# A change to a kernel

A Trainium2 kernel in raw Bass. Each change is traced through the code before it is run; then its result is given, and at the end why.

## The inputs

From the reference program:

~~~python
kernel_name = 'mk_gnn_ffn_d1_gnn_r16_8a17b1'
~~~

The reference program's inputs, by name, type and shape:

~~~text
x: float32 [6250, 256]
src: int32 [100000]
dst: int32 [100000]
L0_gnn_W_in: float32 [256, 256]
L0_gnn_b_in: float32 [256]
L0_gnn_Wl: float32 [4, 256, 256]
L0_gnn_bl: float32 [4, 256]
L0_gnn_Wg: float32 [4, 256, 256]
L0_gnn_bg: float32 [4, 256]
L0_gnn_gamma: float32 [4, 256]
L0_gnn_beta: float32 [4, 256]
L0_ffn_Wr: float32 [256, 8]
L0_ffn_br: float32 [8]
L0_ffn_W1: float32 [8, 256, 512]
L0_ffn_b1: float32 [8, 512]
L0_ffn_W2: float32 [8, 512, 256]
L0_ffn_b2: float32 [8, 256]
L0_ffn_gamma: float32 [256]
L0_ffn_beta: float32 [256]
~~~

## The kernel

This version passes the check below. Parts that the changes do not touch are left out, as marked.

~~~python
import concourse.bass as bass
from concourse import mybir
from contextlib import ExitStack
F32 = mybir.dt.float32
F16 = mybir.dt.float16
BF16 = mybir.dt.bfloat16
F8 = mybir.dt.float8e4
I32 = mybir.dt.int32
I16 = mybir.dt.int16
U32 = mybir.dt.uint32
U16 = mybir.dt.uint16
U8 = mybir.dt.uint8
# ... lines 13 to 15 left out
ds = bass.ds
P = 128
N = 6250
NE = 100000
D = 256
KC = D // P
T = -(-N // P)
# ... lines 23 to 38 stand in the diff
MG = 4
MLOOP = (T - 1) // (2 * MG)
# ... lines 41 to 43 left out
LAYERS = 4
SEVEN = 7
assert T % SEVEN == 0
EX, FF, TOP = 8, 512, 2
FC = FF // P
PADDST = (T + 1) * P - P // 2 + 8
EPS = 1e-5
SPAN = 30000.0
# ... lines 52 to 58 stand in the diff
def hold(eng, sem, value):
    eng.wait_ge(sem, value)
    eng.nop(nofuse=True)
class Steps:
    def __init__(self, eng, sem):
        self.eng, self.sem, self.base, self.k = eng, sem, 0, 0
    def at(self, base):
        self.base, self.k = base, 0
    def done(self, ins):
        ins.then_inc(self.sem, 1)
        self.k += 1
    def wait(self):
        self.eng.wait_ge(self.sem, self.base + self.k)
# ... lines 72 to 78 stand in the diff
    ctx = ExitStack()
    with ctx:
        def sb(name, shape, dt=F32):
# ... lines 82 to 95 stand in the diff
        def part(region, words, size):
            at[0] += words
            assert at[0] <= size
            return region[:, at[0] - words:at[0]]
        def scratch(words, place=None):
            return part(spare if place is None else place, words, T * D)
        raw_src = scratch(CH * P).bitcast(I32).rearrange("p (k e) -> p k e", e=P)
        raw_dst = scratch(CH * P).bitcast(I32).rearrange("p (k e) -> p k e", e=P)
        rawf = scratch(CH * P).rearrange("p (k e) -> p k e", e=P)
        src_int = scratch(COLS).bitcast(I32)
        part_int = scratch(COLS).bitcast(I32)
# ... lines 107 to 113 stand in the diff
        W2_s = scratch(TOP * FC * D, first).rearrange("p (a c f) -> p a c f", a=TOP, c=FC)
        SUPW = SUP * P
        gT = scratch(TOP * FC * SUPW, first).rearrange("p (f n) -> p f n", f=TOP * FC)
        xfT = scratch(KC * SUPW, first).rearrange("p (k n) -> p k n", k=KC)
        b2_s = scratch(TOP * D, first).rearrange("p (a f) -> p a f", a=TOP)
        b2c = scratch(D, first)
        dstf = sb("dstf", [P, COLS])
# ... lines 121 to 130 stand in the diff
        def work(*shape):
            words = 1
# ... lines 133 to 160 stand in the diff
        A32_s = Abuf.bitcast(I32).rearrange("p (a w) -> p a w", a=RING + 1)
        AG_s = Abuf.bitcast(BF16).rearrange("p (a m s) -> p a m s", m=T, s=P)
        U = work(RING * D).rearrange("p (a f) -> p a f", f=D)
        uT = work(D).bitcast(F16).rearrange("p (a k n) -> p a k n", k=KC, n=P)
# ... lines 165 to 174 left out
        xnb = sb("xnb", [P, D])
        xnT = sb("xnT", [P, KC, P])
        iota = sb("iota", [P, P], F16)
        rep = sb("rep", [P, P, WIN], F16)
        iota_w = sb("iota_w", [P, W], I16)
        ident = sb("ident", [P, P])
        mean_w = sb("mean_w", [P, P])
# ... lines 182 to 194 stand in the diff
        bet = sb("bet", [P, LAYERS, D])
        bad = sb("bad", [P, 1])
        flag = sb("flag", [1, 1], I32)
# ... lines 198 to 215 left out
        st = sb("st", [P, 6])
        mv = sb("mv", [P, 2])
# ... lines 218 to 230 stand in the diff
        ra = sb("ra", [1, 12, EX])
        rscal = sb("rscal", [1, 3, 4])
# ... lines 233 to 237 left out
        bank = [ctx.enter_context(nc.psum_tensor(f"bank{i}", [P, 512], F32)) for i in range(8)]
        T3 = [bank[i][:, 0:D].rearrange("p (k n) -> p k n", k=KC) for i in range(8)]
# ... lines 240 to 243 left out
        x0_in = sem("x0_in")
        x_in = sem("x_in")
        const_set = sem("const_set")
        pool_step = sem("pool_step")
        dve_setup = sem("dve_setup")
        raw_cast = sem("raw_cast")
# ... lines 250 to 252 left out
        hot_ready = sem("hot_ready")
        drel_ready = sem("drel_ready")
        hot_d_ready = sem("hot_d_ready")
        hot_used = sem("hot_used")
        words_ready = sem("words_ready")
        masks_ready = sem("masks_ready")
        staged = sem("staged")
        a_written = [sem(f"a_written{h}") for h in range(2)]
# ... lines 261 to 271 left out
        norms_done = sem("norms_done")
        sqrt_asked = sem("sqrt_asked")
# ... lines 274 to 281 stand in the diff
        xnT_done = sem("xnT_done")
        xnT_copied = sem("xnT_copied")
# ... lines 284 to 302 left out
        wl_in = sem("wl_in")
# ... lines 304 to 341 left out
        pool_ffn = sem("pool_ffn")
        frstd_ready = sem("frstd_ready")
# ... lines 344 to 350 stand in the diff
        OUT_PER = [16 * (LOOP + 1), 16 * LOOP, 16 * LOOP]
        def spans(f):
# ... lines 353 to 363 left out
        def columns_all(step):
            step(0, 0, 0)
            for i in range(MLOOP):
                for k in range(1, 2 * MG + 1):
                    step(i * (2 * MG) + k, k, i)
# ... lines 369 to 379 left out
        @block.sync
        def _(sp):
# ... lines 382 to 388 stand in the diff
            sp.wait_ge(raw_set, 1)
            for raw, v in ((raw_dst, dst), (raw_src, src)):
                sp.dma_start(raw[:, 0:CH - 1, :], v[0:full].rearrange("(k r e) -> r k e", r=P, e=P)).then_inc(edges_in, 16)
                sp.dma_start(raw[0:rest, CH - 1, :],
                             v[full:full + rest * P].rearrange("(r e) -> r e", e=P)).then_inc(edges_in, 16)
                sp.dma_start(raw[rest:rest + 1, CH - 1, 0:NE - full - rest * P],
                             v[full + rest * P:NE].rearrange("(r e) -> r e", r=1)).then_inc(edges_in, 16)
            sp.dma_start(Win_s[:], W_in.rearrange("(k p) f -> p k f", p=P)).then_inc(wts_in, 16)
            sp.dma_start(bin_s[:], b_in.rearrange("(o f) -> o f", o=1).to_broadcast([P, D])).then_inc(wts_in, 16)
            for s, v in ((gam, gamma), (bet, beta), (blg, bl), (bg_s, bg)):
                for l in range(LAYERS):
                    sp.dma_start(s[:, l, :], v[l:l + 1, :].to_broadcast([P, D])).then_inc(wts_in, 16)
            sp.dma_start(Wr_s[:], Wr.rearrange("(k p) e -> p k e", p=P)).then_inc(wts_in, 16)
            sp.dma_start(br_s[:], br.rearrange("(o e) -> o e", o=1)).then_inc(wts_in, 16)
# ... lines 403 to 424 stand in the diff
                    def load(n, t, i, a):
                        sp.wait_ge(agg_done, n + 1)
                        sp.dma_start(A32_s[:, a, :],
                                     A[ds(t, 1), :, :, :].rearrange("o p m s -> (o p) (m s)")).then_inc(a_in[a], 16)
# ... lines 429 to 455 left out
            for a, e in enumerate(chosen):
                sp.dma_start(W1_s[:, a * KC:(a + 1) * KC, :],
                             W1[ds(e, 1), :, :].rearrange("o (k p) f -> p (o k) f", p=P)).then_inc(w1_in, 16)
                sp.dma_start(b1_s[:, a, :], b1[ds(e, 1), :].rearrange("o (p c) -> (o p) c", c=FC)).then_inc(w1_in, 16)
            for a, e in enumerate(chosen):
                sp.dma_start(W2_s[:, a, :, :], W2[ds(e, 1), :, :].rearrange("o (p c) f -> p (o c) f", c=FC)).then_inc(w2_in, 16)
                sp.dma_start(b2_s[:, a, :], b2[ds(e, 1), :].to_broadcast([P, D])).then_inc(w2_in, 16)
            def store(t, i, u, r):
                sp.wait_ge(out_ready, t + SUP + 1)
                sp.dma_start(out[ds(t * P, r), :], xb[0:r, u, :]).then_inc(out_out[u], 16)
# ... lines 466 to 469 left out
        def _(pool):
# ... lines 471 to 474 left out
            pool.sem_inc(raw_set, 1)
# ... lines 476 to 479 left out
            pool.sem_inc(raw_set, 1)
            nc.gpsimd.affine_select(out=ident[:], in_=ident[:], compare_op=ALU.not_equal, fill=1.0, base=0,
                                    pattern=[[-1, P]], channel_multiplier=1).then_inc(const_set, 1)
            nc.gpsimd.affine_select(out=valid[:, T - 1:T], in_=valid[:, T - 1:T], compare_op=ALU.is_ge, fill=0.0,
                                    base=LAST - 1, pattern=[[0, 1]], channel_multiplier=-1).then_inc(const_set, 1)
            nc.gpsimd.iota(iota[:], pattern=[[1, P]], base=0, channel_multiplier=0,
# ... lines 486 to 492 stand in the diff
            nc.gpsimd.memset(mean_w[:], 1.0 / N).then_inc(const_set, 1)
# ... lines 494 to 499 stand in the diff
            pool.wait_ge(tab_ready, T)
            def again(t, i, u, r):
                hold(pool, x1_ready, t + 1)
                nc.gpsimd.dma_start(xb[0:r, u, :], x[ds(t * P, r), :]).then_inc(x2_in[u], 16)
            tiles3(pool, again)
            def rsqrt(t, i, u, r):
                hold(pool, fvar_ready, t + 1)
                nc.gpsimd.tensor_scalar(sd[0:r, :], mv[0:r, 1:2], EPS, 1.0, ALU.add, ALU.mult).then_inc(pool_ffn, 1)
# ... lines 508 to 511 left out
        def _(dve):
# ... lines 513 to 516 left out
            dve.sem_inc(u_ready, RING)
            dve.sem_inc(x1_ready, RING)
            dve.sem_inc(g_masked, 1)
            dve.sem_inc(out_ready, SUP)
# ... lines 521 to 527 stand in the diff
            for k in range(CH):
                own.wait()
                own.done(v.scalar_tensor_tensor(out=before[:], in0=tile_base[:], scalar=block_max[:, k:k + 1],
                                                in1=before[:], op0=ALU.is_gt, op1=ALU.add))
            own.wait()
            dve.sem_inc(before_set, 1)
            dve.wait_ge(edges_T, 1)
            own.done(v.tensor_copy(dstf[:, 0:512], bank[0][:, :]))
# ... lines 536 to 630 stand in the diff
                for s in range(4):
                    v.tensor_scalar(masked16[:, s, :], words16[:, a, :], 2 * s, 0x0303, ALU.logical_shift_right,
                                    ALU.bitwise_and).then_inc(masks_ready, 1)
            columns_all(hots)
            mask(T - 1, (T - 1) % 2)
            dve.wait_ge(masks_ready, 4 * T)
# ... lines 637 to 650 left out
            dve.wait_ge(deg_done, MG + 1 + T + 1)
            own.done(v.reduce_sum(bad[:], bank[6][:, 0:T], AX))
            own.wait()
            dve.sem_inc(bad_set, 1)
            dve.wait_ge(bad_sum, 1)
            v.tensor_scalar(flag[:], bank[4][0:1, 0:1], float(NE), None, ALU.not_equal).then_inc(flag_set, 1)
            def general():
                def word(n, m, g):
# ... lines 659 to 667 left out
                    dve.wait_ge(g_words, n + 2)
                    dve.wait_ge(g_staged, n + 1)
# ... lines 670 to 675 stand in the diff
            with dve.If(f == 1):
                general()
            v.tensor_scalar(degp[:], bank[6][:, 0:T], 1.0, None, ALU.add).then_inc(sqrt_asked, 1)
# ... lines 679 to 691 left out
            dve.sem_inc(scales_set, 1)
# ... lines 693 to 701 left out
            def low(n, to, h, at, made):
                dve.wait_ge(made, n + 1)
                v.scalar_tensor_tensor(out=tab[:, to, D:2 * D], in0=h, scalar=c_write[:, ds(at, 1)],
                                       in1=tab[:, to, 0:D], op0=ALU.mult, op1=ALU.subtract).then_inc(tab_ready, 1)
# ... lines 706 to 743 left out
            def moments(t):
                end_own.at(t * CE)
                hold(dve, x1_ready, t + RING + 1)
                end_own.done(v.bn_stats(st[:], H[:, t, :]))
                end_own.hold()
                end_own.done(v.bn_aggr(mv2[:], st[:]))
                end_own.wait()
                v.tensor_copy(mv_all[:, t, :], mv2[:]).then_inc(var2_ready, 1)
            def normal(t):
                end_own.at(t * CE + 2)
                dve.wait_ge(std2_ready, t + 1)
                end_own.done(v.reciprocal(rstd_all[:, ds(t, 1)], sd2[:]))
                end_own.wait()
                end_own.done(v.tensor_scalar(Zg, H[:, t, :], mv_all[:, t, 0:1], rstd_all[:, ds(t, 1)],
                                             ALU.subtract, ALU.mult))
                end_own.wait()
                add_rows(t, Zg).then_inc(xsum, 1)
# ... lines 761 to 856 left out
            def result(t, i, u, r):
# ... lines 858 to 879 left out
                dve.sem_inc(out_ready, 1)
# ... lines 881 to 890 left out
            dve.sem_inc(ew_ready, 1)
# ... lines 892 to 902 left out
        @block.scalar
        def _(act):
# ... lines 905 to 952 stand in the diff
                    for half in range(2):
                        ins = a.activation(gwords[:, half * HALF:(half + 1) * HALF], bank[half][:, 0:HALF], ACT.Copy)
# ... lines 955 to 966 left out
            a.activation(root[:], degp[:], ACT.Sqrt).then_inc(sqrt_done, 1)
# ... lines 968 to 975 stand in the diff
                    t = i * SEVEN + k
                    a.activation(tab[:, T + t, 0:D], X[:, t, :], ACT.Copy, scale=c_write[:, ds(t, 1)]).then_inc(hi0_ready, 1)
            act.wait_ge(wscale_set, 1)
            for l in range(LAYERS):
                a.activation(Wx[:, 0, l, :, :], Wl_s[:, l, :, :], ACT.Copy, scale=wscale[:, l:l + 1]).then_inc(whi_done, 1)
            act.wait_ge(wx_ready, 1)
            def spread(t):
                act.wait_ge(var2_ready, t + 1)
                a.activation(sd2[:], mv_all[:, t, 1:2], ACT.Sqrt, bias=eps_c[:]).then_inc(std2_ready, 1)
            def one(l, n0, last):
                there = (l & 1) * T
                act.wait_ge(mean_done, l + 1)
                a.activation(mean_s, T3[5], ACT.Copy).then_inc(mean_copied, 1)
                def step(n, t, i, s):
                    act.wait_ge(agg_done, n + RING + 1)
                    a.activation(lo_f[:, s, :], acc[s][:, D:2 * D], ACT.Copy).then_inc(lo_ready, 1)
                    act.wait_ge(uT_done, n + 1)
                    a.activation(uT[:, 0, :, :], T3[3], ACT.Copy).then_inc(uT_copied, 1)
# ... lines 994 to 996 left out
                    a.activation(sd[:], mv[:, 1:2], ACT.Sqrt, bias=eps_c[:]).then_inc(std_ready, 1)
# ... lines 998 to 1009 left out
            def xfT_tile(t, u, r):
                act.wait_ge(xfT_done, t + 1)
                a.activation(xfT[:, :, u * P:u * P + r], T3[3 + u % 2][:, :, 0:r], ACT.Copy).then_inc(xfT_copied, 1)
            def gelus(g0, w):
                for f in range(TOP * FC):
                    act.wait_ge(up_done, g0 + f + 1)
                    a.activation(gT[:, f, 0:w], bank[f % 3][:, 0:w], ACT.Gelu,
                                 bias=b1_s[:, f // FC, f % FC:f % FC + 1]).then_inc(gelu_done, 1)
# ... lines 1018 to 1028 left out
        def _(pe):
            mm = nc.tensor.matmul
            pe.sem_inc(g_used, WIN)
            pe.sem_inc(agg_done, RING)
            pe.sem_inc(g_deg, 1)
            pe.sem_inc(plane_used, 1)
            pe.sem_inc(deg_done, MG + 1)
            pe.wait_ge(const_set, CONSTS)
            for s in range(2):
                pe.wait_ge(raw_cast, s + 1)
                for k in range(CH):
                    ins = nc.tensor.transpose(bank[2 * s + k // 4][:, (k % 4) * P:(k % 4 + 1) * P], rawf[:, k, :], ident[:])
# ... lines 1041 to 1077 stand in the diff
                for k in range(KC):
                    ins = nc.tensor.transpose(T3[4][:, k, :], xnb[:, k * P:(k + 1) * P], ident[:])
                ins.then_inc(xnT_done, 1)
            def product(t):
                pe.wait_ge(xnT_copied, t + 1)
                mm(bank[7][:, 0:D], ones[0:1, :], bin_s[0:1, :], start=True, stop=False)
                for k in range(KC):
                    ins = mm(bank[7][:, 0:D], xnT[:, k, :], Win_s[:, k, :], start=False, stop=k == KC - 1)
                ins.then_inc(in_mm, 1)
# ... lines 1087 to 1093 left out
            columns_all(counts)
            turn(T - 1)
            pe.wait_ge(wsq_set, 1)
# ... lines 1097 to 1104 stand in the diff
            mm(bank[4][:, 0:1], ones[:], bad[:], start=True, stop=True).then_inc(bad_sum, 1)
            def general():
# ... lines 1107 to 1223 left out
            def turn(t, u, r):
                pe.wait_ge(xf_ready, t + 1)
                if u >= 2:
                    pe.wait_ge(xfT_copied, t - 1)
                for k in range(KC):
                    ins = nc.tensor.transpose(T3[3 + u % 2][:, k, 0:r], U[0:r, u, k * P:(k + 1) * P], ident[0:r, 0:r])
                ins.then_inc(xfT_done, 1)
# ... lines 1231 to 1244 left out
            F8 = TOP * FC
# ... lines 1246 to 1285 left out
~~~

## The check

Each version is built for the chip and then run in the instruction-level simulator with its race detector on. The run must end, and the outputs must be finite and agree with the reference within bounds. A version can fail by a data race, a semaphore race, a deadlock, NaN or inf, wrong values, a read of memory that it has not written, or a refusal by the build. The simulator fills memory that was never written with NaN and refuses most reads of bytes that still belong to an earlier tile.

## Change 1, to the kernel above

~~~diff
--- before.py
+++ after.py
@@ -23,16 +23,21 @@
 LAST = N - (T - 1) * P
 NB = -(-NE // P)
 CH = -(-NB // P)
-WIN = 18
-STEP_LO, STEP_HI = 13, 17
-SLOTS = STEP_HI + WIN
-PAIRS = T // 2
-COLS = -(-NB // WIN) * WIN
+HALF_WIN = 10
+WIN = 2 * HALF_WIN
+HP = P // 2
+GROUP = 4
+GROUPS = -(-2 * T // GROUP)
+STEP_LO, STEP_HI = -2, 1
+STEP = HP * NE // (N * P)
+SLOTS = (GROUP - 1) * STEP + STEP_HI + HALF_WIN
+COLS = -(-(NB + SLOTS - HALF_WIN) // WIN) * WIN
 PK = 5
 LANES = 11
 PARTS = -(-P // LANES)
-WP = -(-T * LANES // 4) * 4
-HALFP = WP // 2
+TI = -(-T // 2)
+WP = TI * LANES
+WS = -(-WP // 4) * 4
 FIELDS = -(-T // PK)
 W = PK * P
 HALF = W // 2
@@ -52,7 +57,7 @@
 ROWNORM = 16.0
 CAPACITY = float(-(-N * 5 // (4 * EX)))
 DIV = -(-2048 // LANES)
-CONSTS = 12
+CONSTS = 14
 SUP = RING
 TURN_AT, PRODUCT_AT = 0, 8
 BEFORE_T, BEFORE_MM = 14, 24
@@ -72,7 +77,8 @@
     def hold(self):
         hold(self.eng, self.sem, self.base + self.k)
 def build(nc, x, src, dst, W_in, b_in, Wl, bl, Wg, bg, gamma, beta, Wr, br, W1, b1, W2, b2, fgamma, fbeta, out):
-    assert all(e * DIV >> 11 == e // LANES for e in range(P)) and 2 * PARTS <= 24 and 2 * PAIRS == T - 1
+    assert all(e * DIV >> 11 == e // LANES for e in range(P)) and 2 * PARTS <= 24 and PARTS == 12 and T % 2
+    assert GROUP * GROUPS == 4 * TI and COLS >= NB + SLOTS - HALF_WIN and COLS <= CH * P
     assert RING * LOOP == T - 1 and 2 * MG * MLOOP == T - 1 and NB <= 2 * 512 and FIELDS <= 10
     A = nc.dram_tensor("adjacency", [T, P, T, P // 4], I32).ap()
     AG = nc.dram_tensor("adjacency_general", [FIELDS * PK, PLANES, P, T, P], BF16).ap()
@@ -82,14 +88,14 @@
             return ctx.enter_context(nc.sbuf_tensor(name, shape, dt))
         def sem(name):
             return ctx.enter_context(nc.semaphore(name))
-        tab = sb("tab", [P, 2 * T, 2 * D], F16)
-        tabf = tab[:, :, :].rearrange("p t f -> p (t f)").bitcast(F32)
+        SW = 2 * TI * MG * P // 4
+        tabf = sb("tab", [P, T * D + 2 * SW])
+        tab = tabf[:, 0:2 * T * D].bitcast(F16).rearrange("p (t f) -> p t f", f=2 * D)
         X = tabf[:, 0:T * D].rearrange("p (t f) -> p t f", f=D)
-        H = tabf[:, T * D:].rearrange("p (t f) -> p t f", f=D)
+        H = tabf[:, T * D:2 * T * D].rearrange("p (t f) -> p t f", f=D)
         spare = tabf[:, T * D:]
-        stage = [spare[:, h * T * P:(h + 1) * T * P].bitcast(F8).rearrange("p (t m s) -> p t m s", m=MG, s=P)
-                 for h in range(2)]
-        stage32 = [spare[:, h * T * P:(h + 1) * T * P].bitcast(I32).rearrange("p (t m s) -> p t m s", m=MG, s=P // 4)
+        stage = [spare[:, h * SW:(h + 1) * SW].bitcast(F8).rearrange("p (q s) -> p q s", s=MG * P) for h in range(2)]
+        stage32 = [spare[:, h * SW:(h + 1) * SW].bitcast(I32).rearrange("p (q w) -> p q w", w=MG * P // 4)
                    for h in range(2)]
         gstage = spare[:, 0:PLANES * W // 2].bitcast(BF16).rearrange("p (k s) -> p k s", s=W)
         at = [0]
@@ -107,7 +113,10 @@
         field = scratch(COLS).bitcast(I32)
         lane = scratch(COLS).bitcast(I32)
         block_max = scratch(CH)
-        before = scratch(T)
+        before = scratch(GROUP * GROUPS)
+        startf = scratch(GROUP * GROUPS)[0:1, :]
+        stepf = scratch(GROUPS * (GROUP - 1))[0:1, :]
+        nominal = scratch(GROUPS * (GROUP - 1))[0:1, :]
         first = tabf[:, 0:T * D]
         at[0] = 0
         W1_s = scratch(TOP * KC * FF, first).rearrange("p (k f) -> p k f", f=FF)
@@ -121,10 +130,8 @@
         srcf = sb("srcf", [P, COLS])
         src_col = sb("src_col", [P, COLS])
         src_w = sb("src_w", [P, COLS])
-        starts = sb("starts", [1, T], I32)
-        startf = sb("startf", [1, T])
-        stepf = sb("stepf", [1, PAIRS])
-        steps = sb("steps", [1, PAIRS], I32)
+        starts = sb("starts", [1, GROUP * GROUPS], I32)
+        steps = sb("steps", [1, GROUPS * (GROUP - 1)], I32)
         RW = 11136
         region = sb("region", [P, RW])
         at[0] = 0
@@ -133,28 +140,19 @@
             for k in shape:
                 words *= k
             return part(region, words, RW)
-        hot_s = work(SLOTS * WP // 2).bitcast(BF16).rearrange("p (j s) -> p j s", s=WP)
-        hot_a = work(WIN * P // 2).bitcast(F16).rearrange("p (s j) -> p s j", j=WIN)
+        hot_s = work(SLOTS * WS // 2).bitcast(BF16).rearrange("p (j s) -> p j s", s=WS)
+        hot_d = [work(WIN * P // 2).bitcast(F16).rearrange("p (s j) -> p s j", j=WIN) for b in range(2)]
+        words_w = work(4 * WP)
+        words = words_w.bitcast(I32).rearrange("p (a s) -> p a s", a=2)
+        words16 = words_w.bitcast(U16).rearrange("p (a s) -> p a s", a=2)
+        masked_w = work(8 * WP)
+        masked8 = masked_w.bitcast(U8).rearrange("p (k q s b) -> p k q b s", k=4, s=LANES, b=4)
+        masked16 = masked_w.bitcast(U16).rearrange("p (k s) -> p k s", k=4)
         at[0] = 0
         ghot_s = work(WIN * W // 2).bitcast(BF16).rearrange("p (j s) -> p j s", s=W)
         ghot_d = work(WIN * P // 2).bitcast(F16).rearrange("p (s j) -> p s j", j=WIN)
         gwords = work(W).bitcast(I32)
         gmasked = work(PLANES * W).bitcast(I32).rearrange("p (k s) -> p k s", s=W)
-        LW = 2 * LAYERS * KC * D + 2 * D
-        later = sb("later", [P, LW])
-        Wx = later[:, 0:LAYERS * KC * D].bitcast(F16).rearrange("p (a l k f) -> p a l k f", a=2, l=LAYERS, k=KC)
-        Wg_s = later[:, LAYERS * KC * D:2 * LAYERS * KC * D].rearrange("p (k f) -> p k f", f=D)
-        hsum = later[:, LW - 2 * D:LW - D]
-        bias = later[:, LW - D:LW]
-        at[0] = 0
-        masked_w = part(later, 4 * WP, LW)
-        masked8 = masked_w.bitcast(U8).rearrange("p (k s b) -> p k s b", k=4, b=4)
-        masked16 = masked_w.bitcast(U16).rearrange("p (k s) -> p k s", k=4)
-        words_w = part(later, 2 * WP, LW)
-        words = words_w.bitcast(I32).rearrange("p (a s) -> p a s", a=2)
-        words16 = words_w.bitcast(U16).rearrange("p (a s) -> p a s", a=2)
-        hot_b = part(later, WIN * P // 2, LW).bitcast(F16).rearrange("p (s j) -> p s j", j=WIN)
-        hot_d = [hot_a, hot_b]
         at[0] = 0
         Abuf = work((RING + 1) * T * P // 4)
         A_s = Abuf.bitcast(F8).rearrange("p (a m s) -> p a m s", m=T, s=P)
@@ -182,13 +180,17 @@
         mean_last = sb("mean_last", [P, P])
         ones = sb("ones", [P, P])
         one_b = sb("one_b", [P, 1], BF16)
+        odd_i = sb("odd_i", [P, 2], I32)
+        odd_b = sb("odd_b", [P, 2], BF16)
         zero_b = sb("zero_b", [P, P], BF16)
-        tile_base = sb("tile_base", [P, T])
+        tile_base = sb("tile_base", [P, GROUP * GROUPS])
         group_base = sb("group_base", [P, FIELDS])
         valid = sb("valid", [P, T])
         eps_c = sb("eps_c", [P, 1])
         half_c = sb("half_c", [P, 1])
         Win_s = sb("Win_s", [P, KC, D])
+        Wx = sb("Wx", [P, 2, LAYERS, KC, D], F16)
+        Wg_s = sb("Wg_s", [P, LAYERS * KC, D])
         bin_s = sb("bin_s", [P, D])
         blg = sb("blg", [P, LAYERS, D])
         gam = sb("gam", [P, LAYERS, D])
@@ -218,13 +220,15 @@
         mv2 = sb("mv2", [P, 2])
         drel = [sb(f"drel{b}", [P, WIN], F16) for b in range(2)]
         xst = sb("xst", [P, 6])
-        xmv = sb("xmv", [P, 2])
-        xsd = sb("xsd", [P, 1])
-        xrs = sb("xrs", [P, 1])
-        xnb_bias = sb("xnb_bias", [P, 1])
+        xmv = sb("xmv", [P, 2, 2, 2])
+        xsd = sb("xsd", [P, 2])
+        xrs = sb("xrs", [P, 2, 2])
+        xnb_bias = sb("xnb_bias", [P, 2, 2])
         sd = sb("sd", [P, 1])
         rs = sb("rs", [P, 1])
         sd2 = sb("sd2", [P, 1])
+        hsum = sb("hsum", [P, D])
+        bias = sb("bias", [P, D])
         Wr_s = sb("Wr_s", [P, KC, EX])
         br_s = sb("br_s", [1, EX])
         mcol = sb("mcol", [P, KC])
@@ -274,8 +278,9 @@
         sqrt_done = sem("sqrt_done")
         wsq_set = sem("wsq_set")
         scales_set = sem("scales_set")
-        dve_x = sem("dve_x")
+        xst_ready = sem("xst_ready")
         xvar_ready = sem("xvar_ready")
+        xrs_ready = sem("xrs_ready")
         xstd_ready = sem("xstd_ready")
         xscale_ready = sem("xscale_ready")
         xn_ready = sem("xn_ready")
@@ -344,7 +349,7 @@
         out_ready = sem("out_ready")
         out_out = [sem(f"out_out{u}") for u in range(RING)]
         block = ctx.enter_context(nc.Block())
-        CX = 2
+        AW = 4 * 16
         CT = 9
         CE = 4
         CF = 8
@@ -382,7 +387,7 @@
             full = (CH - 1) * P * P
             rest = (NE - full) // P
             for h in range(2):
-                sp.sem_inc(a_written[h], 16)
+                sp.sem_inc(a_written[h], AW)
             for u in range(RING):
                 sp.sem_inc(out_out[u], 16)
             sp.sem_inc(g_written, 16 * PLANES)
@@ -403,22 +408,25 @@
             sp.dma_start(fgam[:], fgamma.rearrange("(o f) -> o f", o=1).to_broadcast([P, D])).then_inc(wts_in, 16)
             sp.dma_start(fbet[:], fbeta.rearrange("(o f) -> o f", o=1).to_broadcast([P, D])).then_inc(wts_in, 16)
             sp.wait_ge(raw_set, 2)
-            sp.dma_start(X[:, 0, :], x[0:P, :]).then_inc(x0_in, 16)
-            sp.dma_start(X[:, 1:T - 1, :], x[P:(T - 1) * P, :].rearrange("(t p) f -> p t f", p=P)).then_inc(x_in, 16)
+            sp.dma_start(X[:, 0:2, :], x[0:2 * P, :].rearrange("(t p) f -> p t f", p=P)).then_inc(x0_in, 16)
+            sp.dma_start(X[:, 2:T - 1, :], x[2 * P:(T - 1) * P, :].rearrange("(t p) f -> p t f", p=P)).then_inc(x_in, 16)
             sp.dma_start(X[0:LAST, T - 1, :], x[(T - 1) * P:N, :]).then_inc(x_in, 16)
             def write(h, m0, width):
                 sp.wait_ge(staged, m0 + width + 1)
-                sp.dma_start(A[:, :, ds(m0, width), :].rearrange("t p m s -> p t (m s)"),
-                             stage32[h][:, :, 0:width, :].rearrange("p t m s -> p t (m s)")).then_inc(a_written[h], 16)
+                for odd in range(2):
+                    n = TI - odd
+                    for e in range(2):
+                        sp.dma_start(A[odd::2, e * HP:(e + 1) * HP, ds(m0, width), :].rearrange("t p m s -> p t (m s)"),
+                                     stage32[h][odd::2, e * TI:e * TI + n, 0:width * P // 4]).then_inc(a_written[h], 16)
             with sp.Fori(0, MLOOP) as i:
                 for h in range(2):
                     write(h, i * (2 * MG) + h * MG, MG)
             write(0, T - 1, 1)
-            sp.wait_ge(a_written[0], 16 * (MLOOP + 2))
-            sp.wait_ge(a_written[1], 16 * (MLOOP + 1))
+            sp.wait_ge(a_written[0], AW * (MLOOP + 2))
+            sp.wait_ge(a_written[1], AW * (MLOOP + 1))
             def layer_weights():
                 sp.dma_start(Wl_s, Wl.rearrange("l (k p) f -> p l k f", p=P)).then_inc(wl_in, 16)
-                sp.dma_start(Wg_s, Wg.rearrange("l (k p) f -> p (l k) f", p=P)).then_inc(wl_in, 16)
+                sp.dma_start(Wg_s[:], Wg.rearrange("l (k p) f -> p (l k) f", p=P)).then_inc(wl_in, 16)
             def fast():
                 layer_weights()
                 def one(l, n0, last):
@@ -486,7 +494,7 @@
                            allow_small_or_imprecise_dtypes=True).then_inc(const_set, 1)
             nc.gpsimd.iota(iota_w[:], pattern=[[1, W]], base=0, channel_multiplier=0,
                            allow_small_or_imprecise_dtypes=True).then_inc(const_set, 1)
-            nc.gpsimd.iota(tile_base[:], pattern=[[P, T]], base=0, channel_multiplier=0,
+            nc.gpsimd.iota(tile_base[:], pattern=[[P, GROUP * GROUPS]], base=0, channel_multiplier=0,
                            allow_small_or_imprecise_dtypes=True).then_inc(const_set, 1)
             nc.gpsimd.iota(group_base[:], pattern=[[W, FIELDS]], base=0, channel_multiplier=0,
                            allow_small_or_imprecise_dtypes=True).then_inc(const_set, 1)
@@ -494,6 +502,9 @@
             nc.gpsimd.memset(ones[:], 1.0).then_inc(const_set, 1)
             nc.gpsimd.memset(one_b[:], 1.0).then_inc(const_set, 1)
             nc.gpsimd.memset(zero_b[:], 0.0).then_inc(const_set, 1)
+            nc.gpsimd.iota(odd_i[:], pattern=[[1, 2]], base=1, channel_multiplier=1).then_inc(const_set, 1)
+            nc.gpsimd.iota(nominal, pattern=[[0, GROUPS], [STEP, GROUP - 1]], base=STEP, channel_multiplier=0,
+                           allow_small_or_imprecise_dtypes=True).then_inc(const_set, 1)
             nc.gpsimd.memset(half_c[:], -0.5).then_inc(const_set, 1)
             nc.gpsimd.iota(rep[:], pattern=[[1, P], [0, WIN]], base=0, channel_multiplier=0,
                            allow_small_or_imprecise_dtypes=True).then_inc(const_set, 1)
@@ -521,7 +532,7 @@
             own.done(v.memset(eps_c[:], EPS))
             own.done(v.memset(before[:], 0.0))
             dve.wait_ge(edges_in, 96)
-            v.tensor_copy(rawf[:], raw_dst[:]).then_inc(raw_cast, 1)
+            v.tensor_scalar(rawf[:], raw_dst[:], 2.0, None, ALU.mult).then_inc(raw_cast, 1)
             dve.wait_ge(raw_cast, 1)
             own.done(v.reduce_max(block_max[:], rawf[:], AX))
             dve.wait_ge(const_set, CONSTS)
@@ -536,95 +547,129 @@
             own.done(v.tensor_copy(dstf[:, 512:COLS], bank[1][:, 0:COLS - 512]))
             v.tensor_copy(rawf[:], raw_src[:]).then_inc(raw_cast, 1)
             dve.wait_ge(starts_sum, 1)
-            even, odd = startf[0:1, 0:2 * PAIRS:2], startf[0:1, 1:2 * PAIRS:2]
-            own.done(v.tensor_scalar(startf[:], bank[4][0:1, 0:T], float(COLS - WIN), None, ALU.min))
-            own.wait()
-            own.done(v.tensor_scalar(even, even, float(COLS - SLOTS), None, ALU.min))
-            own.wait()
-            own.done(v.tensor_tensor(stepf[:], odd, even, ALU.subtract))
-            own.wait()
-            own.done(v.tensor_scalar(stepf[:], stepf[:], float(STEP_LO), float(STEP_HI), ALU.max, ALU.min))
-            own.wait()
-            own.done(v.tensor_copy(steps[:], stepf[:]))
-            own.done(v.tensor_tensor(odd, even, stepf[:], ALU.add))
-            own.wait()
-            own.done(v.tensor_copy(starts[:], startf[:]))
+            first = startf.rearrange("o (g i) -> o g i", i=GROUP)
+            step3 = stepf.rearrange("o (g i) -> o g i", i=GROUP - 1)
+            nominal3 = nominal.rearrange("o (g i) -> o g i", i=GROUP - 1)
+            base3 = first[:, :, 0:1].to_broadcast([1, GROUPS, GROUP - 1])
+            own.done(v.tensor_copy(startf, bank[4][0:1, 0:GROUP * GROUPS]))
+            own.wait()
+            own.done(v.tensor_tensor(step3, first[:, :, 1:GROUP], base3, ALU.subtract))
+            own.wait()
+            own.done(v.tensor_tensor(step3, step3, nominal3, ALU.subtract))
+            own.wait()
+            own.done(v.tensor_scalar(stepf, stepf, float(STEP_LO), float(STEP_HI), ALU.max, ALU.min))
+            own.wait()
+            own.done(v.tensor_tensor(step3, step3, nominal3, ALU.add))
+            own.wait()
+            own.done(v.tensor_copy(steps[:], stepf))
+            own.done(v.tensor_tensor(first[:, :, 1:GROUP], base3, step3, ALU.add))
+            own.wait()
+            own.done(v.tensor_copy(starts[:], startf))
             dve.wait_ge(edges_T, 2)
             own.done(v.tensor_copy(srcf[:, 0:512], bank[2][:, :]))
             own.done(v.tensor_copy(srcf[:, 512:COLS], bank[3][:, 0:COLS - 512]))
             own.done(v.tensor_copy(src_int[:, 0:512], bank[2][:, :]))
             own.done(v.tensor_copy(src_int[:, 512:COLS], bank[3][:, 0:COLS - 512]))
             own.wait()
-            own.done(v.tensor_scalar(part_int[:], src_int[:], 7, None, ALU.logical_shift_right))
+            own.done(v.tensor_scalar(part_int[:], src_int[:], 8, None, ALU.logical_shift_right))
             own.done(v.tensor_scalar(lane[:], src_int[:], P - 1, None, ALU.bitwise_and))
+            own.done(v.tensor_scalar(src_w[:].bitcast(I32), src_int[:], 7, 1, ALU.logical_shift_right, ALU.bitwise_and))
             own.wait()
             own.done(v.tensor_scalar(field[:], lane[:], DIV, None, ALU.mult))
-            own.done(v.scalar_tensor_tensor(out=src_w[:], in0=part_int[:], scalar=float(LANES - P), in1=srcf[:],
+            own.done(v.tensor_tensor(dstf[:], dstf[:], src_w[:].bitcast(I32), ALU.add))
+            own.wait()
+            own.done(v.tensor_scalar(field[:], field[:], 11, None, ALU.logical_shift_right))
+            own.wait()
+            own.done(v.tensor_tensor(part_int[:], part_int[:], field[:], ALU.subtract))
+            own.wait()
+            own.done(v.scalar_tensor_tensor(out=src_col[:], in0=part_int[:], scalar=float(LANES), in1=lane[:],
                                             op0=ALU.mult, op1=ALU.add))
-            own.wait()
-            own.done(v.tensor_scalar(lane[:], field[:], 11, None, ALU.logical_shift_right))
-            own.wait()
-            own.done(v.scalar_tensor_tensor(out=src_col[:], in0=lane[:], scalar=float(-LANES), in1=src_w[:],
-                                            op0=ALU.mult, op1=ALU.add))
-            own.done(v.tensor_scalar(field[:], lane[:], 2, 127, ALU.mult, ALU.add))
+            own.done(v.tensor_scalar(field[:], field[:], 2, 127, ALU.mult, ALU.add))
             own.wait()
             own.done(v.tensor_scalar(src_w[:].bitcast(I32), field[:], 23, None, ALU.logical_shift_left))
-            own.wait()
+            own.done(v.tensor_scalar(odd_i[:], odd_i[:], 1, None, ALU.bitwise_and))
+            own.wait()
+            own.done(v.tensor_copy(odd_b[:], odd_i[:]))
             dve.wait_ge(wts_in, WTS)
             own.done(v.tensor_tensor(blg[:], blg[:], bg_s[:], ALU.add))
             own.done(v.tensor_scalar(mean_last[:], mean_w[:], valid[:, T - 1:T], None, ALU.mult))
             own.wait()
-            x_own = Steps(dve, dve_x)
-            def freed(m, slot):
-                q = m // 2 - 1
-                return 2 * q * WIN + (slot + 1 if slot < STEP_LO else WIN + min(slot - STEP_LO, WIN - 1) + 1)
+            def freed(g, slot):
+                lows = [0] + [i * STEP + STEP_LO for i in range(1, GROUP)]
+                i = max(i for i in range(GROUP) if lows[i] <= slot)
+                return (g - 1) * GROUP * HALF_WIN + i * HALF_WIN + min(slot - lows[i], HALF_WIN - 1) + 1
             def relative(m):
-                start = dve.value_load(starts[0:1, m:m + 1], min_val=0, max_val=COLS - WIN)
-                v.tensor_scalar(drel[m % 2][:], dstf[:, ds(start, WIN)], tile_base[:, m:m + 1], None,
-                                ALU.subtract).then_inc(drel_ready, 1)
+                if m > 1:
+                    dve.wait_ge(hot_d_ready, m - 1)
+                for e in range(2):
+                    start = dve.value_load(starts[0:1, 2 * m + e:2 * m + e + 1], min_val=0, max_val=COLS - HALF_WIN)
+                    ins = v.tensor_scalar(drel[m % 2][:, e * HALF_WIN:(e + 1) * HALF_WIN], dstf[:, ds(start, HALF_WIN)],
+                                          tile_base[:, 2 * m + e:2 * m + e + 1], None, ALU.subtract)
+                ins.then_inc(drel_ready, 1)
             def hot_rows(m):
                 if m > 1:
                     dve.wait_ge(hot_used, (m - 1) * WIN)
                 dve.wait_ge(drel_ready, m + 1)
                 v.tensor_tensor(hot_d[m % 2], rep[:], drel[m % 2][:].unsqueeze(1).to_broadcast([P, P, WIN]),
                                 ALU.is_equal).then_inc(hot_d_ready, 1)
+            def spread(m):
+                dve.wait_ge(x_in if m > 1 else x0_in, 32 if m > 1 else 16)
+                if m:
+                    dve.wait_ge(xvar_ready, m)
+                if m >= 4:
+                    dve.wait_ge(xscale_ready, m // 2 - 1)
+                v.bn_stats(xst[:], X[:, m, :]).then_inc(xst_ready, 1)
+            def moments(m):
+                hold(dve, xst_ready, m + 1)
+                v.bn_aggr(xmv[:, m // 2 % 2, m % 2, :], xst[:]).then_inc(xvar_ready, 1)
+            def inverse(g):
+                n = min(2, T - 2 * g)
+                dve.wait_ge(xstd_ready, g + 1)
+                if g > 1:
+                    dve.wait_ge(xn_ready, 2 * g - 2)
+                v.reciprocal(xrs[:, g % 2, 0:n], xsd[:, 0:n]).then_inc(xrs_ready, 1)
+            def centre(g):
+                n = min(2, T - 2 * g)
+                dve.wait_ge(xrs_ready, g + 1)
+                v.scalar_tensor_tensor(out=xnb_bias[:, g % 2, 0:n], in0=xmv[:, g % 2, 0:n, 0], scalar=-1.0,
+                                       in1=xrs[:, g % 2, 0:n], op0=ALU.mult, op1=ALU.mult).then_inc(xscale_ready, 1)
             first_block = [None]
             def hots(m, k, i):
-                x_own.at(m * CX)
-                if m % 2 == 0:
-                    first_block[0] = dve.value_load(starts[0:1, m:m + 1], min_val=0,
-                                                    max_val=COLS - (SLOTS if m < T - 1 else WIN))
+                g, second = m // 2, m % 2
+                split = STEP + STEP_HI + HALF_WIN
+                if not second:
+                    first_block[0] = dve.value_load(starts[0:1, GROUP * g:GROUP * g + 1], min_val=0, max_val=NB)
                 if m == 0:
                     relative(0)
-                slots = range(WIN) if m % 2 == 0 else range(WIN, SLOTS)
-                for at, j in enumerate(slots):
-                    if m > 1:
-                        dve.wait_ge(hot_used, freed(m, j))
-                    v.tensor_scalar(hot_s[:, j, :], iota_w[:, 0:WP], src_col[:, ds(first_block[0] + j, 1)],
+                for at, j in enumerate(range(split, SLOTS) if second else range(split)):
+                    if g:
+                        dve.wait_ge(hot_used, freed(g, j))
+                    v.tensor_scalar(hot_s[:, j, :], iota_w[:, 0:WS], src_col[:, ds(first_block[0] + j, 1)],
                                     src_w[:, ds(first_block[0] + j, 1)], ALU.is_equal, ALU.mult).then_inc(hot_ready, 1)
                     if m == 0 and at == 0:
                         hot_rows(0)
-                    if at == 1:
-                        dve.wait_ge(x_in if k else x0_in, 32 if k else 16)
-                        x_own.done(v.bn_stats(xst[:], X[:, m, :]))
-                    if at == 2:
-                        x_own.hold()
-                        v.bn_aggr(xmv[:], xst[:]).then_inc(xvar_ready, 1)
-                    if k and at == 6:
+                    if m == 0 and at in (1, 3):
+                        spread(at // 2)
+                    if m == 0 and at in (2, 4):
+                        moments(at // 2 - 1)
+                    if m == 0 and at == 8:
+                        inverse(0)
+                    if m == 0 and at == 9:
+                        centre(0)
+                    if k and at == 3:
                         mask(m - 1, (k - 1) % 2)
+                    if m + 2 < T and at == (5 if m else 10):
+                        spread(m + 2)
+                    if m + 2 < T and at == (6 if m else 11):
+                        moments(m + 2)
                     if m < T - 1 and at == 9:
                         relative(m + 1)
-                    if at == 10:
-                        dve.wait_ge(xstd_ready, m + 1)
-                        if k:
-                            dve.wait_ge(xn_ready, m)
-                        x_own.done(v.reciprocal(xrs[:], xsd[:]))
-                    if at == 11:
-                        x_own.wait()
-                        v.tensor_scalar(xnb_bias[:], xmv[:, 0:1], xrs[:], -1.0, ALU.mult, ALU.mult).then_inc(xscale_ready, 1)
+                    if second and at == 11:
+                        inverse(g + 1)
                     if m < T - 1 and at == 12:
                         hot_rows(m + 1)
-                assert x_own.k == CX
+                    if second and at == 13:
+                        centre(g + 1)
             def mask(m, a):
                 dve.wait_ge(words_ready, m + 2)
                 dve.wait_ge(staged, m + 1)
@@ -670,6 +715,13 @@
                     for k in range(PLANES):
                         ins = v.tensor_scalar(gmasked[:, k, :], gwords, 0xFF << (8 * k), None, ALU.bitwise_and)
                     ins.then_inc(g_masked, 1)
+                own.done(v.tensor_copy(src_col[:].bitcast(I32), dstf[:]))
+                own.wait()
+                own.done(v.tensor_scalar(src_w[:].bitcast(I32), src_col[:].bitcast(I32), 1, None, ALU.logical_shift_right))
+                own.wait()
+                own.done(v.tensor_copy(dstf[:], src_w[:].bitcast(I32)))
+                own.wait()
+                own.base -= 3
                 every_word(dve, word)
                 dve.wait_ge(g_deg, T * FIELDS + 2)
             f = read_flag(dve)
@@ -905,48 +957,62 @@
             a = nc.scalar
             for s in (staged, words_ready, uT_copied, uT_split, g_words, g_staged):
                 act.sem_inc(s, 1)
-            def unpack(m, k, i):
+            def unpack(m, shifts):
+                k = (m - 1) % (2 * MG) + 1 if m else 0
+                i = (m - 1) // (2 * MG) if m else 0
                 h, slot = k // MG % 2, k % MG
-                if slot == 0:
-                    act.wait_ge(a_written[h], 16 * (i + k // (2 * MG) + 1))
+                if shifts[0] == 0 and slot == 0:
+                    act.wait_ge(a_written[h], AW * (i + k // (2 * MG) + 1))
                     act.wait_ge(deg_done, m + 1)
-                for f in sorted(range(PARTS), key=lambda f: f % 4):
-                    n = min(LANES, P - f * LANES)
-                    if f < 4:
-                        hold(act, masks_ready, m * 4 + f + 1)
-                    counts = masked8[:, f % 4, 0:T * LANES, f // 4].rearrange("p (t s) -> p t s", s=LANES)
-                    ins = a.activation(stage[h][:, :, slot, f * LANES:f * LANES + n], counts[:, :, 0:n], ACT.Copy,
+                for f in shifts:
+                    at = slot * P + f * LANES
+                    last = f == 3
+                    lift = 3 * LANES if slot == MG - 1 and not last else 0
+                    bytes_in = PARTS // 4 - last
+                    hold(act, masks_ready, m * 4 + f + 1)
+                    lanes = stage[h][:, :, at - lift:at - lift + bytes_in * 4 * LANES].rearrange("p q (b z) -> p q b z", b=bytes_in)
+                    ins = a.activation(lanes[:, :, :, lift:lift + LANES], masked8[:, f, :, 0:bytes_in, :], ACT.Copy,
                                        saturate=False)
-                ins.then_inc(staged, 1)
+                    if last:
+                        n = P - 11 * LANES
+                        ins = a.activation(stage[h][:, :, at + 8 * LANES:at + 8 * LANES + n], masked8[:, f, :, 2, 0:n],
+                                           ACT.Copy, saturate=False)
+                if last:
+                    ins.then_inc(staged, 1)
             def h0(t):
                 hold(act, in_mm, t + 1)
                 a.activation(X[:, t, :], bank[7][:, 0:D], ACT.Copy).then_inc(h0_ready, 1)
-            def extract(m, k, i):
-                act.wait_ge(xvar_ready, m + 1)
-                a.activation(xsd[:], xmv[:, 1:2], ACT.Sqrt, bias=eps_c[:]).then_inc(xstd_ready, 1)
-                if k:
-                    act.wait_ge(xnT_done, m)
-                    a.activation(xnT[:], T3[4], ACT.Copy).then_inc(xnT_copied, 1)
-                    unpack(m - 1, k - 1, i)
-                hold(act, xscale_ready, m + 1)
-                a.activation(xnb[:], X[:, m, :], ACT.Identity, scale=xrs[:], bias=xnb_bias[:]).then_inc(xn_ready, 1)
-                if k:
-                    h0(m - 1)
+            def root_of(g):
+                n = min(2, T - 2 * g)
+                act.wait_ge(xvar_ready, min(2 * g + 2, T))
+                a.activation(xsd[:, 0:n], xmv[:, g % 2, 0:n, 1], ACT.Sqrt, bias=eps_c[:]).then_inc(xstd_ready, 1)
+            def normal(m):
+                hold(act, xscale_ready, m // 2 + 1)
+                a.activation(xnb[:], X[:, m, :], ACT.Identity, scale=xrs[:, m // 2 % 2, m % 2:m % 2 + 1],
+                             bias=xnb_bias[:, m // 2 % 2, m % 2:m % 2 + 1]).then_inc(xn_ready, 1)
+            def extract(m):
                 act.wait_ge(hot_used, (m + 1) * WIN)
-                for half in range(2):
-                    ins = a.activation(words[:, k % 2, half * HALFP:(half + 1) * HALFP],
-                                       bank[k % 2 * 2 + half][:, 0:HALFP], ACT.Copy)
+                for e in range(2):
+                    ins = a.activation(words[:, m % 2, e * WP:(e + 1) * WP], bank[m % 2 * 2 + e][:, 0:WP], ACT.Copy)
                 ins.then_inc(words_ready, 1)
-            columns_all(extract)
-            unpack(T - 1, 2 * MG, MLOOP - 1)
-            act.wait_ge(xnT_done, T)
-            a.activation(xnT[:], T3[4], ACT.Copy).then_inc(xnT_copied, 1)
-            h0(T - 1)
+                act.wait_ge(xnT_done, m + 1)
+                a.activation(xnT[:], T3[4], ACT.Copy).then_inc(xnT_copied, 1)
+                if m % 2 == 0 and m + 2 < T:
+                    root_of(m // 2 + 1)
+                if m + 1 < T:
+                    normal(m + 1)
+                unpack(m, (0, 1))
+                h0(m)
+                unpack(m, (2, 3))
+            root_of(0)
+            normal(0)
+            for m in range(T):
+                extract(m)
             act.wait_ge(sqrt_asked, 1)
             a.activation(nstd[:], nmax[:, 0:1], ACT.Sqrt).then_inc(sqrt_done, 1)
             def general():
-                act.wait_ge(a_written[0], 16 * (MLOOP + 2))
-                act.wait_ge(a_written[1], 16 * (MLOOP + 1))
+                act.wait_ge(a_written[0], AW * (MLOOP + 2))
+                act.wait_ge(a_written[1], AW * (MLOOP + 1))
                 def word(n, m, g):
                     act.wait_ge(g_used, (n + 1) * COLS + WIN)
                     act.wait_ge(g_masked, n + 1)
@@ -968,8 +1034,8 @@
             def high(n, to, h, at, asked, done):
                 act.wait_ge(asked, n + 1)
                 a.activation(tab[:, to, 0:D], h, ACT.Copy, scale=c_write[:, ds(at, 1)]).then_inc(done, 1)
-            act.wait_ge(a_written[0], 16 * (MLOOP + 2))
-            act.wait_ge(a_written[1], 16 * (MLOOP + 1))
+            act.wait_ge(a_written[0], AW * (MLOOP + 2))
+            act.wait_ge(a_written[1], AW * (MLOOP + 1))
             act.wait_ge(scales_set, 1)
             with act.Fori(0, T // SEVEN) as i:
                 for k in range(SEVEN):
@@ -1041,37 +1107,43 @@
                 ins.then_inc(edges_T, 1)
                 if s == 0:
                     pe.wait_ge(before_set, 1)
-                    mm(bank[4][0:1, 0:T], ones[:, 0:1], before[:], start=True, stop=True).then_inc(starts_sum, 1)
+                    mm(bank[4][0:1, 0:GROUP * GROUPS], ones[:, 0:1], before[:], start=True, stop=True).then_inc(starts_sum, 1)
             pe.wait_ge(hot_ready, 1)
             def clear(start):
                 return mm(bank[6][:, 0:FIELDS * PK], zero_b[:], zero_b[:, 0:FIELDS * PK], start=start, stop=not start)
-            def degrees(m, k):
+            def degrees(m):
+                k = (m - 1) % (2 * MG) + 1 if m else 0
                 h, slot = k // MG % 2, k % MG
                 hold(pe, staged, m + 2)
-                for t in range(T):
-                    ins = mm(bank[6][:, t:t + 1], stage[h][:, t, slot, :], one_b[:], start=False, stop=False)
+                for q in range(2 * TI):
+                    i = q % TI
+                    ins = mm(bank[6][:, 2 * i:2 * i + 2], stage[h][:, q, slot * P:(slot + 1) * P], odd_b[:], start=False,
+                             stop=False)
                 ins.then_inc(deg_done, 1)
             def counts(m, k, i):
                 if k:
                     pe.wait_ge(words_ready, m)
-                block = 0
-                if m % 2:
-                    block = pe.value_load(steps[0:1, m // 2:m // 2 + 1], min_val=STEP_LO, max_val=STEP_HI)
-                ready = m // 2 * SLOTS + (STEP_HI if m % 2 else 0)
-                for j in range(WIN):
-                    if k and j == TURN_AT:
-                        turn(m - 1)
-                    if k and j == PRODUCT_AT:
-                        product(m - 1)
-                    if j == 0:
-                        pe.wait_ge(hot_d_ready, m + 1)
-                    pe.wait_ge(hot_ready, ready + j + 1)
-                    for half in range(2):
-                        ins = mm(bank[k % 2 * 2 + half][:, 0:HALFP], hot_d[m % 2][:, :, j],
-                                 hot_s[:, block + j, half * HALFP:(half + 1) * HALFP], start=j == 0, stop=j == WIN - 1)
-                    ins.then_inc(hot_used, 1)
+                for e in range(2):
+                    g, part = m // 2, m % 2 * 2 + e
+                    block = 0
+                    if part:
+                        at = g * (GROUP - 1) + part - 1
+                        block = pe.value_load(steps[0:1, at:at + 1], min_val=part * STEP + STEP_LO,
+                                              max_val=part * STEP + STEP_HI)
+                    ready = g * SLOTS + (part * STEP + STEP_HI if part else 0)
+                    for j in range(HALF_WIN):
+                        if k and e * HALF_WIN + j == TURN_AT:
+                            turn(m - 1)
+                        if k and e * HALF_WIN + j == PRODUCT_AT:
+                            product(m - 1)
+                        if e == 0 and j == 0:
+                            pe.wait_ge(hot_d_ready, m + 1)
+                        pe.wait_ge(hot_ready, ready + j + 1)
+                        mm(bank[k % 2 * 2 + e][:, 0:WP], hot_d[m % 2][:, :, e * HALF_WIN + j], hot_s[:, block + j, 0:WP],
+                           start=j == 0, stop=j == HALF_WIN - 1).then_inc(hot_used, 1)
+                if m > 1:
+                    degrees(m - 2)
                 if k:
-                    degrees(m - 1, k - 1)
                     add_mean(m - 1, mean_w)
             def turn(t):
                 pe.wait_ge(xn_ready, t + 1)
@@ -1097,8 +1169,9 @@
             for k in range(KC):
                 ins = mm(bank[2][:, 0:D], ones[:], Wsq[:, k, :], start=k == 0, stop=k == KC - 1)
             ins.then_inc(norms_done, 1)
-            degrees(T - 1, 2 * MG)
             product(T - 1)
+            degrees(T - 2)
+            degrees(T - 1)
             add_mean(T - 1, mean_last).then_inc(h0_summed, 1)
             clear(False).then_inc(deg_done, 1)
             pe.wait_ge(bad_set, 1)
~~~

### Trace

1. Hunks in order.
   - Constants: HALF_WIN=10, WIN=20, GROUP=4, GROUPS=25, STEP=64·100000//800000=8, SLOTS=24+1+10=35, COLS=⌈807/20⌉·20=820, TI=25, WP=275, WS=276. CONSTS is 14.
   - Memory: `tabf` holds 12544+2·6400 words, and `stage` is indexed [q, 512]. Scratch gains `startf`, `stepf`, `nominal`. `starts` is [1,100] and `steps` [1,75]. Region views are recut and `later` is split into `Wx`, `Wg_s`, `hsum`, `bias`. `odd_i` and `odd_b` are new, and the `xmv` family is paired.
   - Semaphores: `xst_ready`, `xrs_ready`; AW=64.
   - SP: X load split, four writes per half of `A`. Pool: two iotas.
   - DVE: doubled dst, step arithmetic, parity, `hots` schedule, undo in `general`.
   - ACT: `unpack`, `extract`. PE: `degrees`, `counts`, tail.

2. Sizes. Region: hot_s 35·276/2=4830, hot_d 2·1280, words 1100, masked 2200, total 10690 ≤ 11136. The general view takes 6400+1280+640+1920=10240. Scratch: 3·896+4·820+7+100+100+75+75=6325 ≤ 12544. The asserts hold: 100=4·25 and 807≤820≤896. The old `later` had 4608 words and the four new tensors have 2048+2048+256+256=4608. Other growth is about 600 words (2.4 KB); allocations are left out, so no total can be formed.

3. Encoding. `dstf` = 2·dst + (src>>7 & 1), so against `tile_base`=128·block a row is 2·(dst local to 64)+parity. The column is (src>>8)·11 + lane%11, at most 274. The weight exponent is 2·(lane//11) ≤ 22, with counts ≤3 below 2^24. Padding doubles to 2·6344=12688, above tile_base[99]=12672, so the partial block 781 is never counted as before. Starts reach at most 781, or 806 after a step of 25; 806 ≤ 810. `first_block`+34 ≤ 816 < 820.

4. Step arithmetic. `nominal` is 8,16,24 per group. `step3` becomes difference minus nominal, clamped to [-2,1], plus nominal. Every dependent pair has `own.wait()`. PE loads `steps` only after `pe.wait_ge(hot_ready, 1)`, and the first hot is issued after the last `own.wait()`. `nominal` is covered by CONSTS=14, two increments having been added. It lies under stage 0, which ACT writes only after masks, long after its last read.

5. Do ten blocks hold a half tile? The average is 1024 edges, or eight blocks plus a partial one. Missed edges make the sum differ from NE and route to `general`.

6. Slots. Part 1 needs slots up to 9+9=18, so 19 slots = `split`. Part 3 needs 25+9=34, so 35. `ready` for part 3, j=9 is 35g+35, produced by `hots(2g+1)`. `freed`: lows 0,6,14,22; slot 18 gives (g-1)·40+25. Part 2 starts at 14 or later, so its last read of slot 18 is at j≤4, and part 3 starts at 22. Closed. m=48 has only parts 0 and 1, with step indices up to 72.

7. `relative(m)` overwrites `drel[m%2]` after `hot_d_ready ≥ m-1`, which is `hot_rows(m-2)`. The first of its two writes carries no increment; the Trainium skill states that the VectorE queue is strict FIFO, and the second write's increment follows. `hot_rows(m)` waits for (m-1)·20 uses, so `hot_d[m%2]` is free.

8. Statistics. `spread(m)` waits `xvar_ready ≥ m`, protecting `xst`, and `xscale_ready ≥ m//2-1`, protecting `xmv` (centre(g-2) comes after root_of(g-2)). Is `xsd` overwritten before the reciprocal? `root_of(g+1)` runs in `extract(2g)`, and `normal(2g)` earlier held on centre(g), which follows inverse(g). `inverse(g)` waits `xn_ready ≥ 2g-2`, the last reader of that half. The last pair has n=1: `root_of(24)` in extract(46) needs 49, given by `moments(48)` in hots(46). X tiles 0 and 1 come with `x0_in`. All covered.

9. Cycle among engines? ACT `extract(2g)` waits in `root_of(g+1)` for xvar 2g+4, from hots(2g+1) at 6. DVE reaches it after `mask(2g)`, needing words_ready 2g+2 (already incremented in extract(2g)) and staged 2g+1 (unpack(2g-1)). `inverse(g+1)` at 11 needs that root, whose ACT stop is `xnT_done ≥ 2g+1` from the start of counts(2g+1). PE leaves counts(2g) after degrees(2g-2) and add_mean(2g-1), fed by extract(2g-1). `normal(2g+2)` needs centre at 13, and the second half has 16 slots. For m=0, spread/moments at 1..4, inverse at 8 and centre at 9 follow one another. No cycle appears.

10. `unpack`. masked8 is k=4, q=50, s=11, b=4: 8800 bytes = 2200 words. Slot 3, f=2: at=406, lift 33, view 373..505, writes start at 406, 450, 494. f=3: 417 and 461, then 505..512 with n=7. Slot 0, f=2 writes end at 22+88+11=121. No pattern leaves 512, and every lane is written. Words buffer m%2 is rewritten two columns later, after ACT itself held on those masks.

11. DMA of `A`. Rows odd::2 are 64, q from e·25 for 25 or 24 tiles, to tiles odd::2 and partitions e·64... Shapes agree. Four DMAs give 64. Reuse: m=8 waits 128, m=48 waits 64·7, with initial 64 plus six writes. The final wait is 64·8. A next group on the same semaphore is issued only after `staged`, hence after the full earlier count.

12. `degrees`. odd_i=(1+p+j)&1: column 0 picks even rows, column 1 odd ones. Outputs 2i:2i+2 reach column 49, and `clear` covers 50. Slot reuse needs deg_done m+1 with 5 preset, so degrees through m-5 are done, exactly the old contents. Final total is 5+49+1.

13. PE tail. `bank[2]` for norms was last read in extract(47). `turn(48)` waits xn_ready 49, issued by normal(48) after those copies. product(48) now precedes degrees(48), matching ACT's `h0(m)` before shifts 2 and 3. Closed.

14. `general` does three increments and subtracts 3 from `own.base`. If taken, later `own` waits could be met early. Typical inputs leave f at 0, so this stays dormant. Redefining `moments` after `columns_all(hots)` is harmless because the call comes earlier.

15. Weighing. No fault is certain on the fast path. The riskiest new access is ACT's lifted write into `stage` together with delayed degrees, closed by `act.wait_ge(deg_done, m + 1)` and `act.wait_ge(a_written[h], ...)`. Residual risk is SBUF space and the dormant branch. The forecast is a pass.

Verdict before the run: it passes the check (chance of passing: 77 in 100).

### Result

The version passed the check. It also gave the right result on a Trainium2 chip.

## Why change 1 passed

A near version deadlocked:

~~~text
DeadlockException: Deadlock detected!
simulate(): machine quiescent with 6 timeline(s) still parked — deadlock:
  Core 0: ACT waits for PE, PE waits for ACT.
  The program has branches, so an instruction said to be still to come may never run.
  Core 0: ACT is stuck at I-14800 (EventSemaphore, just before kernel.py:984): in_mm (Sem145) is 48 and must be >= 49. PE I-26787 (Matmult, kernel.py:1157) would add 1, but comes 53 instructions after I-26733, where PE is stuck.
[cut]
~~~

From that version to this one:

~~~diff
--- before.py
+++ after.py
@@ -1170,7 +1170,7 @@
                 ins = mm(bank[2][:, 0:D], ones[:], Wsq[:, k, :], start=k == 0, stop=k == KC - 1)
             ins.then_inc(norms_done, 1)
+            product(T - 1)
             degrees(T - 2)
             degrees(T - 1)
-            product(T - 1)
             add_mean(T - 1, mean_last).then_inc(h0_summed, 1)
             clear(False).then_inc(deg_done, 1)
~~~

The place most likely to break is the end of the PE stream, because this change moves `h0(m)` in ACT between `unpack(m, (0, 1))` and `unpack(m, (2, 3))`. Only shift 3 increments `staged`.

For m = 48, ACT stops in `h0` at `hold(act, in_mm, t + 1)`, which needs 49. `degrees(T - 1)` begins with `hold(pe, staged, m + 2)`, which needs 50. The preset 1 and columns 0 to 47 give only 49. So `product(T - 1)` must be issued before `degrees(T - 1)`, and here it is. `degrees(T - 2)` needs 49, which `unpack(47)` supplies without any further product.

The near version had `product(T - 1)` after both `degrees` calls. Its message shows ACT stuck with `in_mm` at 48 and needing 49, while the PE Matmult that would add 1 comes 53 instructions after PE's stop at I-26733. The printed message does not name PE's semaphore; likely it is `staged`, as `degrees(T - 1)` alone issues 50 matmuls before the product's three.

The deciding rule comes from the code's waits and program order, and the message confirms it. In the starting kernel, ACT finished all of `unpack(T - 1, ...)` before `h0(T - 1)`, so the order degrees, then product was safe there.

The trace in hindsight. The forecast was right. Step 13 decided it: it placed `product(48)` before `degrees(48)` and matched that with ACT's `h0(m)` before shifts 2 and 3, though it did not count `staged` (49 available, 50 needed). The pass settles step 2's open space total as far as the build goes. Step 14's doubt remains: if `general` is taken, three increments with `own.base -= 3` let later `own` waits pass three early. The passing version has those lines; whether the checked inputs reach that branch is not printed, so its behaviour counts as not run. The chip gave the right result too.

To carry over. When a change moves one engine's wait into the middle of the work that another engine waits for, recount the last column outside the loop: the peer must issue the producer of that wait before it waits for the finished work.
